# A change to a kernel

A Trainium2 kernel in raw Bass. Each change is traced through the code before it is run; then its result is given, and at the end why.

## The inputs

From the reference program:

~~~python
kernel_name = 'mk_conv_preact_d1_conv_nhwc16_r2_6c1e6b'
_drawn_inputs = setup_inputs
def setup_inputs(seed: int=0):
    np.random.seed(seed)
    _w = jnp.asarray
    def _rec_inputs():
        import jax
        import jax.numpy as jnp
        _gk = jax.random.key(seed)
        x = -0.0002928 + 1 * jax.random.normal(jax.random.fold_in(_gk, 1), (8, 256, 32, 16), jnp.float32)
        return x
    x = _rec_inputs()
    def _L0_conv_setup():
        import jax, jax.numpy as jnp
        import numpy as np
        B, S, C_IN, M = (8, 256, 32, 16)
        C_OUT, N_HEADS = (32, 8)
        C_H = C_OUT * N_HEADS
        def _mv_linear(x, W, b):
            return jnp.einsum('oc,bscm->bsom', W, x) + b[None, None, :, None]
        key = jax.random.key(seed)
        ks = jax.random.split(key, 9)
        scale = 0.02
        return {'x': jax.random.normal(ks[0], (B, S, C_IN, M), dtype=jnp.float32), 'Wq': jax.random.normal(ks[1], (C_H, C_IN), dtype=jnp.float32) * scale, 'bq': jnp.zeros((C_H,), dtype=jnp.float32), 'Wk': jax.random.normal(ks[2], (C_H, C_IN), dtype=jnp.float32) * scale, 'bk': jnp.zeros((C_H,), dtype=jnp.float32), 'Wv': jax.random.normal(ks[3], (C_H, C_IN), dtype=jnp.float32) * scale, 'bv': jnp.zeros((C_H,), dtype=jnp.float32), 'Wo': jax.random.normal(ks[4], (C_OUT, C_H), dtype=jnp.float32) * scale, 'bo': jnp.zeros((C_OUT,), dtype=jnp.float32)}
    _L0_conv_all = _L0_conv_setup()
    _L0_conv_in = {k: v for k, v in _L0_conv_all.items() if k in ('Wq', 'bq', 'Wk', 'bk', 'Wv', 'bv', 'Wo', 'bo')}
    del _L0_conv_all
    return {'x': x, 'L0_conv_Wq': _L0_conv_in['Wq'], 'L0_conv_bq': _L0_conv_in['bq'], 'L0_conv_Wk': _L0_conv_in['Wk'], 'L0_conv_bk': _L0_conv_in['bk'], 'L0_conv_Wv': _L0_conv_in['Wv'], 'L0_conv_bv': _L0_conv_in['bv'], 'L0_conv_Wo': _L0_conv_in['Wo'], 'L0_conv_bo': _L0_conv_in['bo']}
def setup_inputs(seed=0):
    import zlib
    import numpy as np
    out = dict(_drawn_inputs(seed))
    spreads = {'L0_conv_bq': (0.0, 0.388),
     'L0_conv_bk': (0.0, 0.338),
     'L0_conv_bv': (0.0, 0.1),
     'L0_conv_bo': (0.0, 0.1)}
    factors = {'L0_conv_Wq': 8.0, 'L0_conv_Wk': 3.111}
    for name, (base, spread) in spreads.items():
        noise = np.random.default_rng([zlib.crc32(name.encode()), seed]).standard_normal(out[name].shape)
        drawn = base * np.exp(spread * noise) if base else spread * noise
        out[name] = jnp.asarray(drawn.astype(out[name].dtype))
    for name, factor in factors.items():
        out[name] = (out[name] * factor).astype(out[name].dtype)
    return out
~~~

## The kernel

This version passes the check below. Parts that the changes do not touch are left out, as marked.

~~~python
import numpy as np
from contextlib import ExitStack
import concourse.bass as bass
from concourse import mybir
B, S, C, M = 8, 256, 32, 16
CH = 256
G = 8
P = 128
Q = P // C
T = M // Q
SC = S // P
HC = CH // P
PER_GROUP = S * C * (M // G)
EPS = 1e-5
NP = 3
ST = NP * (C + 1)
DIAG = 0
# ... lines 18 to 49 stand in the diff
            return j
    return None
def shape_constants():
# ... lines 53 to 56 left out
    for hf in range(2):
        rows = (p // C) % 2 == hf
        k[rows, MEAN + hf * P:MEAN + (hf + 1) * P] = -1.0 / (PER_GROUP * C)
# ... lines 60 to 66 stand in the diff
    k[p, PAIR + p // (2 * C)] = 1.0
    return k
# ... lines 69 to 74 left out
def build(nc, x_rows, x_cols, wq_stack, wk_rep, bk_rep, wv, wo, bv, bo_rep, consts, later, y_cols):
    f32 = mybir.dt.float32
    f32r = mybir.dt.float32r
    ALU = mybir.AluOpType
# ... lines 79 to 85 stand in the diff
    with ctx:
        def sb(name, shape, dt=f32):
            return ctx.enter_context(nc.sbuf_tensor(name, shape, dt))
        def bank(name):
            return ctx.enter_context(nc.psum_tensor(name, [P, 512], f32))
        def sem(name):
            return ctx.enter_context(nc.semaphore(name))
        k_sb = sb("k_sb", [P, NCONST])
        k2_sb = sb("k2_sb", [P, NLATER])
        wq_raw = sb("wq_raw", [ST, CH])
# ... lines 96 to 98 left out
        wk_sb = sb("wk_sb", [P, CH])
        bk_sb = sb("bk_sb", [P, CH])
        wv_sb = sb("wv_sb", [P, HC, C])
        wo_sb = sb("wo_sb", [P, HC, C])
        wobv = sb("wobv", [P, HC, C])
        bv_sb = sb("bv_sb", [P, HC])
# ... lines 105 to 110 stand in the diff
        xcT = sb("xcT", [P, 2, T, S])
# ... lines 112 to 114 left out
        nmT = sb("nmT", [P, B, T])
        gram = sb("gram", [P, T, C + 1])
# ... lines 117 to 121 left out
        gnorm = sb("gnorm", [P, 2, T, C])
        ssum = sb("ssum", [P, 2, T])
        sblk = sb("sblk", [P, 2, Q, T])
        t_sb = sb("t_sb", [P, 2, T + 1, CH])
# ... lines 126 to 128 left out
        rowsum = sb("rowsum", [P, NE // Q, Q, HC])
        e_sb = sb("e_sb", [P, NE, HC, CH])
        recip = sb("recip", [P, T, Q, HC, C])
        a_sb = sb("a_sb", [P, CH])
        aT = sb("aT", [P, HC, M])
        ws = sb("ws", [P, HC, T, Q, C])
        wn = sb("wn", [P, T, C])
        wf = sb("wf", [P, 2, T, C])
        beff = sb("beff", [P, 2, T])
        yb = sb("yb", [P, 2, T, S])
        s_bank = [bank(f"s_bank{i}") for i in range(NS)]
        acc = bank("acc")
        bx = bank("bx")
# ... lines 142 to 147 stand in the diff
        xT_loaded = [sem(f"xT_loaded{j}") for j in range(B)]
# ... lines 149 to 163 left out
        gram_done = sem("gram_done")
# ... lines 165 to 169 left out
        rs2_done = sem("rs2_done")
# ... lines 171 to 177 stand in the diff
        hi_done = sem("hi_done")
# ... lines 179 to 185 left out
        inverted = sem("inverted")
        summed = sem("summed")
        acc_read = sem("acc_read")
        a_mm = sem("a_mm")
        a_done = sem("a_done")
        ws_done = sem("ws_done")
        xcT_done = sem("xcT_done")
        w_mm = sem("w_mm")
# ... lines 194 to 217 stand in the diff
                          ).then_inc(stacked_first[g][q], 16)
        def low_first(eng, q, g):
            eng.dma_start(stack[2 * C:3 * C, 0, q, 2 * g:2 * g + 2, :].bitcast(f32),
                          t_parts[C * q:C * q + C, 0, 1, 2 * g:2 * g + 2, :].bitcast(f32)
                          ).then_inc(stacked_first[g][q], 16)
        def bias(eng, side, part):
            dst = stack[NP * C:NP * C + 2, side] if part == 0 else stack[NP * C + 2:ST, side]
            src = t_parts[0:2 * M, side, 0, T, :] if part == 0 else t_parts[0:M, side, 1, T, :]
            eng.dma_start(dst.bitcast(f32), src.bitcast(f32)).then_inc(bias_stacked[side], 16)
        diag_m = k_sb[:, DIAG:DIAG + C]
        same_m = k_sb[:, SAME:SAME + P]
# ... lines 229 to 235 stand in the diff
        def _(sp):
            def load_rows(j):
                sp.dma_start(xs[:, j], x_rows[j]).then_inc(xs_loaded[j], 16)
            def load_cols(j):
                sp.dma_start(xT[:, j], x_cols[j]).then_inc(xT_loaded[j], 16)
            def stack_up(j):
                side = j % 2
                after(sp, scores, M * (j - 1))
                sp.wait_ge(hi_done, j)
# ... lines 245 to 253 left out
                bias(sp, side, 0)
                sp.wait_ge(parts_done, j)
                bias(sp, side, 1)
# ... lines 257 to 266 stand in the diff
                sp.wait_ge(hi_first[g], 1)
                for q in range(Q):
                    high_first(sp, q, g)
            sp.wait_ge(lo_first[1], 1)
# ... lines 271 to 273 left out
            for b in range(B):
# ... lines 275 to 280 left out
                if b + 2 < B:
# ... lines 282 to 288 stand in the diff
            sp.wait_ge(y_stored[B % 2], 16 * (B // 2))
            sp.wait_ge(y_stored[(B - 1) % 2], 16 * (B // 2 + 1))
        @block.tensor
        def _(pe):
            def sum_rows(j):
                src = rows_of(pe, j)
                dst = stat_bank(j)
                if j >= 2:
                    pe.wait_ge(vare_done, 1 if j == 2 else j)
# ... lines 298 to 304 stand in the diff
            def mean(j):
                pe.wait_ge(part_done, j + 1)
                dst = stat_bank(j)
                for hf in range(2):
                    mm = nc.tensor.matmul(dst[:, 4 * hf:4 * hf + 4], k_sb[:, MEAN + P * hf:MEAN + P * hf + P],
                                          part[:, :], start=True, stop=True)
                mm.then_inc(mean_mm, 1)
            def gram_of(j):
                pe.wait_ge(mean_done, j + 1)
                if j < 2:
                    pe.wait_ge(centred_by_dve, j + 1)
                if j != 1:
                    pe.wait_ge(centred, max(j, 1))
                if j == 0:
                    pe.wait_ge(set_zeros, 2)
                after(pe, a_done, j - 3)
                dst = stat_bank(j)
                for t in range(T):
                    for ch in range(SC):
                        for q in range(Q):
                            mm = nc.tensor.matmul(dst[C * q:C * q + C, (C + 1) * t:(C + 1) * (t + 1)],
                                                  xc[:, ch, Q * t + q, 0:C], xc[:, ch, Q * t + q, :],
                                                  start=(ch == 0), stop=(ch == SC - 1))
                mm.then_inc(gram_mm, 1)
# ... lines 329 to 363 stand in the diff
                side = b % 2
# ... lines 365 to 373 left out
                for h in range(HC):
                    mm = nc.tensor.matmul(s_bank[p % NS][:, CH * h:CH * h + CH], wq_st[:, P * h:P * h + P],
                                          stack[:, side, p % Q, p // Q, :], start=True, stop=True)
                mm.then_inc(scores, 1)
            def column_sums(b, t, h):
                if h == 0:
                    pe.wait_ge(inverted, T * b + t + 1)
                    if t == 0:
                        after(pe, acc_read, b)
                    if b == 0 and t == 0:
# ... lines 384 to 395 stand in the diff
                pe.wait_ge(vare_done, min(j + 4, B))
                for h in range(HC):
                    mm = nc.tensor.matmul(bx[:, M * h:M * h + M], a_sb[:, P * h:P * h + P], pick_m,
                                          start=True, stop=True)
                mm.then_inc(a_mm, 1)
# ... lines 401 to 439 stand in the diff
                        rows = slice(C * q, C * q + C)
                        nc.tensor.matmul(dst[rows, 0:CH], src[rows, 0:C], src[rows, 0:CH], start=True, stop=True)
            def element(b):
                last = b == B - 1
                at = OUT_LAST if last else OUT_FIRST if b == 1 else OUT
# ... lines 445 to 486 stand in the diff
            keep_busy(s_bank[3], k_sb, 1)
            gram_of(0)
            mean(1)
# ... lines 490 to 504 stand in the diff
            score(0, 1)
            keep_busy(s_bank[3], wk_sb, 1)
            score(0, 2)
            keep_busy(s_bank[3], wk_sb, 1)
            for b in range(B):
                element(b)
            for h in range(HC):
                column_sums(B - 1, T - 1, h)
            keep_busy(s_bank[0], wk_sb, 1)
            a_columns(B - 1)
# ... lines 515 to 521 stand in the diff
                dve.wait_ge(part_mm, j + 1)
                after(dve, mean_mm, j)
                nc.vector.tensor_reduce(part[:, :], stat_bank(j)[:, 0:CH].rearrange("p (g e) -> p g e", g=G // 2),
                                        op=ALU.add, axis=AX.X).then_inc(part_done, 1)
            def read_mean(j):
# ... lines 527 to 533 left out
            def read_gram(j):
                dve.wait_ge(gram_mm, j + 1)
                after(dve, sblk_done, j)
                nc.vector.tensor_copy(gram[:, :, :].rearrange("p t c -> p (t c)"),
                                      stat_bank(j)[:, 0:T * (C + 1)]).then_inc(gram_done, 1)
            def sum_diagonal(j):
                dve.wait_ge(diag_done, j + 1)
                nc.vector.tensor_reduce(trace[:, :], gdiag[:, :, :], op=ALU.add, axis=AX.X).then_inc(trace_done, 1)
            def read_variance(j):
                dve.wait_ge(var_mm, j + 1)
                after(dve, rs_done, j)
                after(dve, ssum_done, j)
                if j == 0:
                    dve.wait_ge(k2_loaded, 16)
# ... lines 548 to 561 stand in the diff
                after(dve, parts_done, j - 2)
                nc.vector.scalar_tensor_tensor(t_sb[0:2 * M, j % 2, T, :], bk_sb[0:2 * M, :], rows_all[0:2 * M, :],
                                               by[0:2 * M, 0:CH], ALU.mult, ALU.add).then_inc(tb_done, 1)
            def high_part(j):
                dve.wait_ge(t_read, T * (j + 1))
                dve.wait_ge(tb_done, j + 1)
                nc.vector.tensor_copy(t_parts[:, j % 2, 0].rearrange("p t n -> p (t n)"),
                                      t_sb[:, j % 2].rearrange("p t n -> p (t n)")).then_inc(hi_done, 1)
            def maximum(b, p):
                dve.wait_ge(scores, M * b + p + 1)
                nc.vector.tensor_reduce(negmax[:, p % NS, :],
                                        s_bank[p % NS][:, :].rearrange("p (h n) -> p h n", h=HC),
# ... lines 574 to 580 stand in the diff
                nc.vector.tensor_copy(a_sb[:, :], acc[:, 0:CH]).then_inc(acc_read, 1)
            def read_a(j):
                dve.wait_ge(a_mm, j + 1)
                after(dve, w_mm, j)
                nc.vector.tensor_copy(aT[:, :, :].rearrange("p h m -> p (h m)"),
                                      bx[:, 0:HC * M]).then_inc(a_done, 1)
            def read_weights(j):
# ... lines 588 to 608 stand in the diff
                last = b == B - 1
                at = OUT_LAST if last else OUT_FIRST if b == 1 else OUT
                for p in range(M):
                    slot = M * b + p
                    if p + LEAD < M:
                        maximum(b, p + LEAD)
                    elif not last:
                        maximum(b + 1, p + LEAD - M)
# ... lines 617 to 650 stand in the diff
            def centre_first(j, parts):
                dve.wait_ge(mean_done, j + 1)
                after(dve, gram_mm, j)
                src = rows_of(dve, j)
                for ch, groups in parts:
                    shift = nm[:, 0:groups, None, None].to_broadcast([P, groups, M // G, C])
                    last = nc.vector.tensor_tensor(
                        xc[:, ch, :, 0:C].rearrange("p (g k) c -> p g k c", g=G)[:, 0:groups],
                        src[:, ch].rearrange("p (g k) c -> p g k c", g=G)[:, 0:groups], shift, ALU.add)
                last.then_inc(centred_by_dve, 1)
# ... lines 661 to 667 left out
            def scaled_first(j):
                dve.wait_ge(vare_done, j + 1)
                nc.vector.reciprocal(rs2[:, :], vare[:, 0:T]).then_inc(rs2_done, 1)
                dve.wait_ge(rs2_done, j + 1)
                nc.vector.tensor_tensor(gnorm[:, j], gram[:, :, 0:C], rs2[:, :, None].to_broadcast([P, T, C]),
                                        ALU.mult).then_inc(gnorm_done, 1)
            def split_first(g):
                dve.wait_ge(t_read, 2 * g + 2)
                rows = t_sb[:, 0, 2 * g:2 * g + 2, :]
                nc.vector.tensor_copy(t_parts[:, 0, 0, 2 * g:2 * g + 2, :], rows).then_inc(hi_first[g], 1)
                dve.wait_ge(hi_first[g], 1)
# ... lines 679 to 689 stand in the diff
            read_mean(1)
            read_variance(0)
# ... lines 692 to 697 stand in the diff
            split_first(0)
            diagonal_first(1)
            read_gram(1)
            sum_diagonal(1)
            sum_groups(2)
# ... lines 703 to 725 left out
            def add_identity_last(j):
                dve.wait_ge(wn_done, j + 1)
                nc.vector.tensor_tensor(wf[:, j % 2], wn[:, :, :], diag_m[:, None, :].to_broadcast([P, T, C]),
                                        ALU.add).then_inc(wf_done, 1)
# ... lines 730 to 736 left out
            read_odd(B - 1)
        @block.scalar
        def _(act):
            def exponentials(b, p):
# ... lines 741 to 774 stand in the diff
            nc.scalar.preload_act_table(ACT.Exp)
            act.wait_ge(bias_split, 1)
            bias(act, 0, 0)
# ... lines 778 to 780 left out
            bias(act, 0, 1)
            for q in range(1, Q):
# ... lines 783 to 789 stand in the diff
                pool.wait_ge(mean_done, j + 1)
                src = rows_of(pool, j)
                shift = nm[:, G // 2:G, None, None].to_broadcast([P, G // 2, M // G, C])
                nc.gpsimd.tensor_tensor(xc[:, 1, :, 0:C].rearrange("p (g k) c -> p g k c", g=G)[:, G // 2:G],
                                        src[:, 1].rearrange("p (g k) c -> p g k c", g=G)[:, G // 2:G], shift,
                                        ALU.add).then_inc(centred, 1)
            def centre_rows(j):
                pool.wait_ge(mean_done, j + 1)
                src = rows_of(pool, j)
# ... lines 799 to 805 left out
            def column_means(j):
                after(pool, mean_cols_done, j)
                nc.gpsimd.tensor_tensor(nm_own[:, :, :], nm[:, :].rearrange("p (t k) -> p t k", k=2),
                                        pair_m[:, None, :].to_broadcast([P, T, 2]), ALU.mult).then_inc(nm_own_done, 1)
# ... lines 810 to 812 left out
            def diagonal(j):
                pool.wait_ge(gram_done, j + 1)
# ... lines 815 to 821 left out
            def scaled_gram(j):
# ... lines 823 to 829 stand in the diff
                pool.wait_ge(rs_done, j + 1)
                after(pool, tb_mm, j)
                after(pool, t_read, T * (j - 1))
                nc.gpsimd.tensor_tensor(ssum[:, j % 2, 0::2], gram[:, 0::2, C], rs[:, j, 0::2], ALU.mult)
# ... lines 834 to 839 left out
            def high_part(j):
                pool.wait_ge(t_read, T * (j + 1))
                pool.wait_ge(tb_done, j + 1)
# ... lines 843 to 849 stand in the diff
                                        ALU.mult, ALU.add).then_inc(wq_split, 1)
                pool.wait_ge(wq_split, 2)
                nc.gpsimd.tensor_tensor(wq_st[:, :], wq_part[:, :], wq_raw[:, :], ALU.add).then_inc(wq_split, 1)
            def split_bias_first():
                pool.wait_ge(tb_done, 1)
                rows = t_sb[0:2 * M, 0, T, :]
                nc.gpsimd.tensor_copy(t_parts[0:2 * M, 0, 0, T, :], rows).then_inc(bias_split, 1)
# ... lines 857 to 859 left out
            def low_part(j):
                pool.wait_ge(hi_done, j)
                nc.gpsimd.tensor_tensor(t_parts[:, j % 2, 1], t_sb[:, j % 2], t_parts[:, j % 2, 0].bitcast(f32),
                                        ALU.subtract).then_inc(parts_done, 1)
# ... lines 864 to 870 stand in the diff
                pool.wait_ge(a_done, j + 1)
                after(pool, w_mm, j)
                nc.gpsimd.tensor_tensor(ws[:, :, :, :, :].rearrange("p h t q c -> p h (t q) c"),
                                        wo_sb[:, :, None, :].to_broadcast([P, HC, M, C]),
                                        aT[:, :, :, None].to_broadcast([P, HC, M, C]), ALU.mult
# ... lines 876 to 884 stand in the diff
            nc.gpsimd.memset(xc[:, :, :, C:C + 1], 1.0).then_inc(set_zeros, 1)
# ... lines 886 to 894 stand in the diff
            scaled_sums(1)
# ... lines 896 to 898 left out
            low_part(1)
# ... lines 900 to 905 stand in the diff
            def element(b):
# ... lines 907 to 931 left out
    x, wq, bq, wk, bk, wv, bv, wo, bo = (np.asarray(a) for a in (
        x, L0_conv_Wq, L0_conv_bq, L0_conv_Wk, L0_conv_bk, L0_conv_Wv, L0_conv_bv, L0_conv_Wo, L0_conv_bo))
# ... lines 934 to 942 left out
        "bo_rep": np.tile(bo, Q)[:, None],
# ... lines 944 to 956 left out
~~~

## The check

Each version is built for the chip and then run in the instruction-level simulator with its race detector on. The run must end, and the outputs must be finite and agree with the reference within bounds. A version can fail by a data race, a semaphore race, a deadlock, NaN or inf, wrong values, a read of memory that it has not written, or a refusal by the build. The simulator fills memory that was never written with NaN and refuses most reads of bytes that still belong to an earlier tile. The race detector takes semaphore waits and drains, with what follows from them, as order. Queue order serves between TensorE's matmuls and transposes, except in the row-tile case below; on another engine it does not order a compute instruction's write after an earlier compute instruction's read, whatever the distance. It also counts as data races, when nothing orders them, two engines on one PSUM bank and 32-partition quadrant, reads included; two matmuls from different row tiles of one tiling mode into one bank and quadrant; and two Pool instructions in which different Q7 cores both read or both write the same 16 partitions, the cores being counted from each operand's start partition. A wait on an engine's compute instruction covers its earlier compute instructions. Most reads of SBUF or PSUM bytes last written under another tensor's name are refused, padding included.

## Change 1, to the kernel above

~~~diff
--- before.py
+++ after.py
@@ -18,32 +18,33 @@
 SAME = DIAG + C
 MEAN = SAME + P
 PICK = MEAN + 2 * P
-ONES = PICK + M
-LOMASK = ONES + C
+LOMASK = PICK + M
 OWN = LOMASK + 1
 PAIR = OWN + Q
 NCONST = PAIR + 2
 SWAP = 0
 EPSILON = SWAP + P
 NLATER = EPSILON + T + 2
-ANCHOR = {2: 7, 3: 22, 4: 36, **{j: M * (j - 2) + 3 for j in range(5, B)}}
+ANCHOR = {2: 8, 3: 22, 4: 36, **{j: M * (j - 2) + 4 for j in range(5, B)}}
 CHAIN = dict(
-    sum_rows=-19, mean=-16, gram=-11, variance=-6, t_product=0, tb_product=5,
-    sum_groups=-18, read_mean=-15, read_gram=-9, sum_diagonal=-8, read_variance=-5,
-    read_t0=1, read_t1=2, read_t2=3, read_t3=4, read_tb=6,
+    sum_rows=-19, mean=-16, gram=-12, variance=-6, t01_product=0, t23_product=1, tb_product=5,
+    sum_groups=-17, read_mean=-15, read_gram=-10, sum_diagonal=-8, read_variance=-5,
+    read_t1=2, read_t3=3, read_t0=4, read_t2=5, read_tb=7,
 )
 EARLY = {
-    2: {**CHAIN, **dict(gram=-7, variance=-4, read_gram=-6, sum_diagonal=-5, read_variance=-3)},
-    3: {**CHAIN, **dict(sum_rows=-17, mean=-14, gram=-10, sum_groups=-16, read_mean=-13)},
-    4: {**CHAIN, **dict(sum_rows=-18, mean=-15, sum_groups=-17, read_mean=-14)},
+    2: {**CHAIN, **dict(gram=-8, read_gram=-7, sum_diagonal=-6, variance=-5, read_variance=-4)},
+    3: {**CHAIN, **dict(sum_rows=-17, mean=-14, gram=-10, sum_groups=-16, read_mean=-13, read_gram=-9)},
+    4: {**CHAIN, **dict(sum_rows=-18)},
 }
-OUT = dict(read_acc=3, a_columns=5, read_a=6, weights=13, read_weights=15,
-           y_product=11, read_even=12, read_odd=12)
-OUT_FIRST = {**OUT, **dict(a_columns=7, read_a=8)}
-OUT_LAST = dict(read_acc=3, a_columns=4, read_a=5, weights=8, read_weights=10,
-                y_product=1, read_even=2, read_odd=3,
-                y_second=12, read_even_second=13, read_odd_second=13)
-BUSY = {(1, 3): 1, (1, 5): 1, (B - 1, 1): 2, (B - 1, 5): 2, (B - 1, 6): 1, (B - 1, 9): 1}
+OUT = dict(read_acc=4, a_columns=5, read_a=6, weights=12, read_weights=13,
+           y01_product=13, read_y0=14)
+OUT_NEXT = dict(y23_product=0, read_y2=1, read_odd=2)
+OUT_FIRST = {**OUT, **dict(a_columns=6, read_a=7)}
+OUT_LAST = dict(read_acc=4, a_columns=5, read_a=6, weights=9, read_weights=10,
+                y01_product=4, y23_product=5, read_y0=5, read_y2=6, read_odd=7,
+                y01_second=12, y23_second=13, read_y0_second=13, read_y2_second=14, read_odd_second=14)
+BUSY = {(0, 1): 1, (0, 2): 1, (0, 3): 1, (0, 5): 1, (1, 3): 1, (1, 5): 1,
+        (B - 1, 3): 1, (B - 1, 8): 1, (B - 1, 9): 1, (B - 1, 11): 1}
 def due(step, slot):
     for j, anchor in ANCHOR.items():
         if slot == anchor + EARLY.get(j, CHAIN)[step]:
@@ -60,7 +61,6 @@
     for m in range(M):
         t, q = m // Q, m % Q
         k[C * (q ^ (t % 2)) + t, PICK + m] = 1.0
-    k[:, ONES:ONES + C] = 1.0
     k[1:2 * C:2, LOMASK] = -1.0
     k[NP * C + 1, LOMASK] = -1.0
     k[p, OWN + p // C] = 1.0
@@ -79,7 +79,7 @@
     ACT = mybir.ActivationFunctionType
     AX = mybir.AxisListType
     NS = 4
-    NE = 2 * Q
+    NE = 3 * Q
     LEAD = 2
     AHEAD = 3
     ctx = ExitStack()
@@ -105,6 +105,7 @@
         bo_sb = sb("bo_sb", [P, 1])
         rows_all = sb("rows_all", [P, 1])
         half = sb("half", [P, T])
+        ones = sb("ones", [P, C])
         xs = sb("xs", [P, B, SC, M, C])
         xT = sb("xT", [P, B, T, S])
         xc = sb("xc", [P, SC, M, C + 1])
@@ -142,6 +143,9 @@
         by = bank("by")
         bz = bank("bz")
         k_loaded = sem("k_loaded")
+        wk_loaded = sem("wk_loaded")
+        bk_loaded = sem("bk_loaded")
+        wq_loaded = sem("wq_loaded")
         k2_loaded = sem("k2_loaded")
         w_loaded = sem("w_loaded")
         xs_loaded = [sem(f"xs_loaded{j}") for j in range(B)]
@@ -171,7 +175,8 @@
         gnorm_done = sem("gnorm_done")
         ssum_done = sem("ssum_done")
         sblk_done = sem("sblk_done")
-        t_mm = sem("t_mm")
+        t01_mm = sem("t01_mm")
+        t23_mm = sem("t23_mm")
         tb_mm = sem("tb_mm")
         t_read = sem("t_read")
         tb_done = sem("tb_done")
@@ -194,24 +199,29 @@
         wn_done = sem("wn_done")
         wf_done = sem("wf_done")
         beff_done = sem("beff_done")
-        y_mm = sem("y_mm")
-        even_read = sem("even_read")
+        y01_mm = sem("y01_mm")
+        y23_mm = sem("y23_mm")
+        y0_read = sem("y0_read")
+        y2_read = sem("y2_read")
         odd_read = sem("odd_read")
         y_stored = [sem(f"y_stored{side}") for side in range(2)]
         def after(eng, s, count):
             if count > 0:
                 eng.wait_ge(s, count)
         def rows_of(eng, j):
-            eng.wait_ge(xs_loaded[j], 16)
+            eng.wait_ge(xs_loaded[j], 32 if j == 0 else 16)
             return xs[:, j]
         def stat_bank(j):
             return acc if j == 1 else bx
         def across(q):
             return slice(C * (q ^ 1), C * (q ^ 1) + C)
-        def odd_t_bank(j):
-            return {0: s_bank[0], 1: acc}.get(j, by)
-        def odd_y_bank(j):
-            return bx if j == B - 1 else by
+        def t_bank(j, t):
+            if j == 0:
+                return (bz, s_bank[0], s_bank[1], s_bank[2])[t]
+            return bz if t % 2 == 0 else acc if j == 1 else by
+        def t_cols(j, t):
+            i = 0 if j == 0 else t // 2
+            return slice(CH * i, CH * i + CH)
         def high_first(eng, q, g):
             part = t_parts[C * q:C * q + C, 0, 0, None, 2 * g:2 * g + 2, :].to_broadcast([C, 2, 2, CH])
             eng.dma_start(stack[0:2 * C, 0, q, 2 * g:2 * g + 2, :].bitcast(f32), part.bitcast(f32)
@@ -229,7 +239,6 @@
         pick_m = k_sb[:, PICK:PICK + M]
         own_m = k_sb[:, OWN:OWN + Q]
         pair_m = k_sb[:, PAIR:PAIR + 2]
-        ones_m = k_sb[:, ONES:ONES + C]
         swap_m = k2_sb[:, SWAP:SWAP + P]
         block = ctx.enter_context(nc.Block())
         @block.sync
@@ -257,10 +266,13 @@
                 for q in range(Q):
                     low(q)
             def store(j):
-                sp.wait_ge(even_read, j + 1)
+                sp.wait_ge(y0_read, j + 1)
+                sp.wait_ge(y2_read, j + 1)
                 sp.wait_ge(odd_read, j + 1)
                 sp.dma_start(y_cols[j], yb[:, j % 2]).then_inc(y_stored[j % 2], 16)
-            for j in range(4):
+            sp.dma_start(xs[:, 0, 0], x_rows[0, :, 0]).then_inc(xs_loaded[0], 16)
+            sp.dma_start(k_sb[:, :], consts).then_inc(k_loaded, 16)
+            for j in range(1, 4):
                 load_rows(j)
             load_cols(0)
             for g in range(2):
@@ -282,7 +294,7 @@
                     stack_up(b + 2)
             store(B - 3)
             store(B - 2)
-            for h, done in ((1, odd_read), (0, even_read)):
+            for h, done in ((1, odd_read), (0, y2_read)):
                 sp.wait_ge(done, B)
                 sp.dma_start(y_cols[B - 1, :, h::2, :], yb[:, (B - 1) % 2, h::2, :]
                              ).then_inc(y_stored[(B - 1) % 2], 16)
@@ -298,7 +310,7 @@
                 for ch in range(SC):
                     for hf in range(2):
                         k = 2 * ch + hf
-                        mm = nc.tensor.matmul(dst[C * k:C * k + C, 0:CH], ones_m,
+                        mm = nc.tensor.matmul(dst[C * k:C * k + C, 0:CH], ones[:, :],
                                               src[:, ch, 8 * hf:8 * hf + 8, :].rearrange("p m c -> p (m c)"),
                                               start=True, stop=True)
                 mm.then_inc(part_mm, 1)
@@ -329,35 +341,33 @@
             def variance(j):
                 pe.wait_ge(gram_done, j + 1)
                 pe.wait_ge(trace_done, j + 1)
+                after(pe, beff_done, j - 3)
                 if j == 0:
                     pe.wait_ge(k2_loaded, 16)
                 nc.tensor.matmul(stat_bank(j)[:, 0:T], same_m, trace[:, :], start=True, stop=True)
                 nc.tensor.matmul(stat_bank(j)[:, T:T + 2], swap_m, gram[:, 1::2, C], start=True, stop=True
                                  ).then_inc(var_mm, 1)
-            def t_product(j):
+            def t_product(j, first, done):
                 pe.wait_ge(gnorm_done, j + 1)
                 after(pe, t_read, T * j)
                 after(pe, tb_done, j)
-                after(pe, beff_done, j - 3)
-                after(pe, even_read, j - 4)
+                after(pe, y2_read, j - 4)
                 after(pe, odd_read, j - 4)
-                odd = odd_t_bank(j)
-                if odd is acc:
+                if j == 1:
                     pe.wait_ge(vare_done, 2)
-                for i in range(2):
-                    cols = slice(CH * i, CH * i + CH)
-                    for q in range(Q):
-                        rows = slice(C * q, C * q + C)
-                        nc.tensor.matmul(bz[rows, cols], gnorm[rows, j % 2, 2 * i, :], wk_sb[rows, :],
-                                         start=True, stop=True)
-                        mm = nc.tensor.matmul(odd[across(q), cols], gnorm[rows, j % 2, 2 * i + 1, :], wk_sb[rows, :],
-                                              start=True, stop=True)
-                mm.then_inc(t_mm, 1)
+                even, odd, cols = t_bank(j, first), t_bank(j, first + 1), t_cols(j, first)
+                for q in range(Q):
+                    rows = slice(C * q, C * q + C)
+                    nc.tensor.matmul(even[rows, cols], gnorm[rows, j % 2, first, :], wk_sb[rows, :],
+                                     start=True, stop=True)
+                    mm = nc.tensor.matmul(odd[across(q), cols], gnorm[rows, j % 2, first + 1, :], wk_sb[rows, :],
+                                          start=True, stop=True)
+                mm.then_inc(done, 1)
             def tb_product(j):
                 pe.wait_ge(sblk_done, j + 1)
                 after(pe, tb_done, j)
                 if j >= 2:
-                    pe.wait_ge(t_read, T * (j + 1))
+                    pe.wait_ge(t_read, T * j + 2)
                 nc.tensor.matmul(by[0:2 * M, 0:CH], sblk[:, :, :, :].rearrange("p k q t -> p (k q t)"), wk_sb[:, :],
                                  start=True, stop=True).then_inc(tb_mm, 1)
             def score(b, p):
@@ -384,12 +394,13 @@
                         pe.wait_ge(t_read, 2 * T)
                 for q in range(Q):
                     mm = nc.tensor.matmul(acc[C * q:C * q + C, 0:CH], recip[:, t, q, h, :],
-                                          e_sb[:, (Q * t + q) % NE, h, :],
+                                          e_sb[:, (M * b + Q * t + q) % NE, h, :],
                                           start=(t == 0 and h == 0), stop=(t == T - 1 and h == HC - 1))
                 if h == HC - 1:
                     mm.then_inc(summed, 1)
             def a_columns(j):
                 if j == 0:
+                    pe.wait_ge(w_loaded, 16 * 4)
                     pe.wait_ge(set_pool, 1)
                 pe.wait_ge(acc_read, j + 1)
                 pe.wait_ge(mean_done, min(j + 5, B))
@@ -401,39 +412,35 @@
             def weights(j):
                 pe.wait_ge(ws_done, j + 1)
                 pe.wait_ge(a_done, j + 1)
-                pe.wait_ge(tb_done, min(j + 4, B))
-                after(pe, odd_read, j)
+                pe.wait_ge(gram_done, min(j + 5, B))
                 for h in range(HC):
                     for q in range(Q):
-                        nc.tensor.matmul(by[C * q:C * q + C, 0:T * C], wv_sb[:, h, :], ws[:, h, :, q, :],
+                        nc.tensor.matmul(bx[C * q:C * q + C, 0:T * C], wv_sb[:, h, :], ws[:, h, :, q, :],
                                          start=(h == 0), stop=(h == HC - 1))
                 for h in range(HC):
                     for q in range(Q):
                         step = Q + 1 if q % 2 == 0 else Q - 1
                         a_q = aT[:, h, :].rearrange("p (u v) -> p u v", v=2 * Q)[:, :, q:q + step + 1:step]
-                        mm = nc.tensor.matmul(by[C * q:C * q + C, P:P + T], wobv[:, h, :], a_q,
+                        mm = nc.tensor.matmul(bx[C * q:C * q + C, P:P + T], wobv[:, h, :], a_q,
                                               start=(h == 0), stop=(h == HC - 1))
                 mm.then_inc(w_mm, 1)
-            def y_product(j):
+            def y_product(j, first, done):
                 pe.wait_ge(wf_done, j + 1)
                 pe.wait_ge(xcT_done, j + 1)
                 pe.wait_ge(t_read, T * min(j + 5, B))
                 pe.wait_ge(tb_done, min(j + 5, B))
-                pe.wait_ge(beff_done, j + 1)
-                after(pe, even_read, j)
+                after(pe, y2_read, j)
                 after(pe, odd_read, j)
-                odd = odd_y_bank(j)
-                if odd is bx:
-                    pe.wait_ge(a_done, B)
-                for i in range(2):
-                    cols = slice(S * i, S * i + S)
-                    for q in range(Q):
-                        rows = slice(C * q, C * q + C)
-                        nc.tensor.matmul(bz[rows, cols], wf[rows, j % 2, 2 * i, :], xcT[rows, j % 2, 2 * i, :],
-                                         start=True, stop=True)
-                        mm = nc.tensor.matmul(odd[across(q), cols], wf[rows, j % 2, 2 * i + 1, :],
-                                              xcT[rows, j % 2, 2 * i + 1, :], start=True, stop=True)
-                mm.then_inc(y_mm, 1)
+                if first == 2:
+                    pe.wait_ge(y0_read, j + 1)
+                cols = slice(S * (first // 2), S * (first // 2) + S)
+                for q in range(Q):
+                    rows = slice(C * q, C * q + C)
+                    nc.tensor.matmul(bz[rows, cols], wf[rows, j % 2, first, :], xcT[rows, j % 2, first, :],
+                                     start=True, stop=True)
+                    mm = nc.tensor.matmul(by[across(q), cols], wf[rows, j % 2, first + 1, :],
+                                          xcT[rows, j % 2, first + 1, :], start=True, stop=True)
+                mm.then_inc(done, 1)
             def keep_busy(dst, src, count):
                 for _ in range(count):
                     for q in range(Q):
@@ -445,42 +452,56 @@
                 for p in range(M):
                     slot = M * b + p
                     if (b, p) in BUSY:
-                        if last:
-                            pe.wait_ge(even_read, B - 2 if p > at["y_product"] else B - 3)
+                        if b == 0:
+                            pe.wait_ge(tb_done, 2)
+                            keep_busy(by, wk_sb, BUSY[b, p])
                         else:
-                            pe.wait_ge(t_read, T * (b + 2))
-                        keep_busy(bz, wk_sb, BUSY[b, p])
+                            if last:
+                                pe.wait_ge(y2_read, B - 2 if p > at["y01_product"] else B - 3)
+                            else:
+                                pe.wait_ge(t_read, T * (b + 2))
+                            keep_busy(bz, wk_sb, BUSY[b, p])
                     if p + AHEAD < M:
                         score(b, p + AHEAD)
                     elif not last:
                         score(b + 1, p + AHEAD - M)
+                    if b >= 3 and p == OUT_NEXT["y23_product"]:
+                        y_product(b - 3, 2, y23_mm)
                     if (j := due("sum_rows", slot)) is not None:
                         sum_rows(j)
-                    if slot >= Q + 1 and p % Q in (1, 2):
-                        n = (slot - Q - 1) // Q
-                        column_sums(n // T, n % T, p % Q - 1)
+                    if slot >= Q + 2 and p % Q in (2, 3):
+                        n = (slot - Q - 2) // Q
+                        column_sums(n // T, n % T, p % Q - 2)
+                    if (j := due("mean", slot)) is not None:
+                        mean(j)
+                    if last and p == at["y01_product"]:
+                        y_product(b - 2, 0, y01_mm)
+                    if last and p == at["y23_product"]:
+                        y_product(b - 2, 2, y23_mm)
+                    if (j := due("t01_product", slot)) is not None:
+                        t_product(j, 0, t01_mm)
+                    if (j := due("t23_product", slot)) is not None:
+                        t_product(j, 2, t23_mm)
                     if b >= 1 and p == at["a_columns"]:
                         a_columns(b - 1)
-                    if (j := due("mean", slot)) is not None:
-                        mean(j)
-                    if (j := due("t_product", slot)) is not None:
-                        t_product(j)
+                    if (j := due("gram", slot)) is not None:
+                        gram_of(j)
                     if (j := due("tb_product", slot)) is not None:
                         tb_product(j)
-                    if (j := due("gram", slot)) is not None:
-                        gram_of(j)
                     if b >= 1 and p == at["weights"]:
                         weights(b - 1)
-                    if b >= 2 and p == at["y_product"]:
-                        y_product(b - 2)
-                    if last and p == at["y_second"]:
-                        y_product(b - 1)
                     if (j := due("variance", slot)) is not None:
                         variance(j)
+                    if 2 <= b < B - 1 and p == at["y01_product"]:
+                        y_product(b - 2, 0, y01_mm)
+                    if last and p == at["y01_second"]:
+                        y_product(b - 1, 0, y01_mm)
+                    if last and p == at["y23_second"]:
+                        y_product(b - 1, 2, y23_mm)
             pe.wait_ge(set_zeros, 1)
-            keep_busy(s_bank[3], t_sb[:, 0, T, :], 4)
+            keep_busy(s_bank[3], t_sb[:, 0, T, :], 3)
+            sum_rows(0)
             pe.wait_ge(k_loaded, 16)
-            sum_rows(0)
             keep_busy(s_bank[3], k_sb, 1)
             mean(0)
             sum_rows(1)
@@ -490,15 +511,18 @@
             keep_busy(s_bank[3], k_sb, 1)
             variance(0)
             sum_rows(2)
-            pe.wait_ge(w_loaded, 16 * 7)
-            t_product(0)
+            pe.wait_ge(wk_loaded, 16)
+            t_product(0, 0, t01_mm)
+            keep_busy(s_bank[3], wk_sb, 1)
             tb_product(0)
             gram_of(1)
-            keep_busy(s_bank[3], wk_sb, 2)
+            t_product(0, 2, t23_mm)
+            keep_busy(s_bank[3], wk_sb, 3)
             variance(1)
             mean(2)
-            keep_busy(s_bank[3], wk_sb, 1)
-            t_product(1)
+            keep_busy(s_bank[3], wk_sb, 2)
+            t_product(1, 0, t01_mm)
+            t_product(1, 2, t23_mm)
             tb_product(1)
             score(0, 0)
             keep_busy(s_bank[3], wk_sb, 1)
@@ -515,7 +539,8 @@
             keep_busy(s_bank[0], wk_sb, 4)
             weights(B - 1)
             keep_busy(s_bank[0], wk_sb, 2)
-            y_product(B - 1)
+            y_product(B - 1, 0, y01_mm)
+            y_product(B - 1, 2, y23_mm)
         @block.vector
         def _(dve):
             def sum_groups(j):
@@ -548,14 +573,13 @@
                 nc.vector.tensor_tensor(vare[:, :], stat_bank(j)[:, 0:T + 2], k2_sb[:, EPSILON:EPSILON + T + 2], ALU.add
                                         ).then_inc(vare_done, 1)
             def read_t(j, t):
-                dve.wait_ge(t_mm, j + 1)
+                dve.wait_ge(t01_mm if j == 0 and t < 2 else t23_mm, j + 1)
                 dve.wait_ge(ssum_done, j + 1)
                 after(dve, parts_done, j - 2)
                 if j == 2:
                     dve.wait_ge(lo_first[1], 1)
-                src = bz if t % 2 == 0 else odd_t_bank(j)
                 mm = nc.vector.scalar_tensor_tensor(t_sb[:, j % 2, t, :], bk_sb[:, :], ssum[:, j % 2, t:t + 1],
-                                                    src[:, CH * (t // 2):CH * (t // 2) + CH], ALU.mult, ALU.add)
+                                                    t_bank(j, t)[:, t_cols(j, t)], ALU.mult, ALU.add)
                 mm.then_inc(t_read, 1)
             def read_tb(j):
                 dve.wait_ge(tb_mm, j + 1)
@@ -574,7 +598,7 @@
                                         op=ALU.max, axis=AX.X, negate=True).then_inc(maxed, 1)
             def invert(b, t):
                 dve.wait_ge(exped, M * b + Q * (t + 1))
-                nc.vector.reciprocal(recip[:, t, :, :, t], rowsum[:, t % 2, :, :]).then_inc(inverted, 1)
+                nc.vector.reciprocal(recip[:, t, :, :, t], rowsum[:, (T * b + t) % (NE // Q), :, :]).then_inc(inverted, 1)
             def read_acc(j):
                 dve.wait_ge(summed, T * (j + 1))
                 after(dve, a_mm, j)
@@ -588,21 +612,21 @@
                 dve.wait_ge(w_mm, j + 1)
                 dve.wait_ge(rs_done, j + 1)
                 after(dve, wf_done, j)
-                nc.vector.tensor_tensor(wn[:, :, :], by[:, 0:T * C].rearrange("p (t c) -> p t c", t=T),
+                nc.vector.tensor_tensor(wn[:, :, :], bx[:, 0:T * C].rearrange("p (t c) -> p t c", t=T),
                                         rs[:, j, :, None].to_broadcast([P, T, C]), ALU.mult).then_inc(wn_done, 1)
             def read_bias(j):
                 dve.wait_ge(w_mm, j + 1)
                 dve.wait_ge(mean_cols_done, j + 1)
-                after(dve, even_read, j - 1)
+                after(dve, y2_read, j - 1)
                 after(dve, odd_read, j - 1)
-                nc.vector.scalar_tensor_tensor(beff[:, j % 2, :], by[:, P:P + T], bo_sb[:, :], nmT[:, j, :],
+                nc.vector.scalar_tensor_tensor(beff[:, j % 2, :], bx[:, P:P + T], bo_sb[:, :], nmT[:, j, :],
                                                ALU.add, ALU.subtract).then_inc(beff_done, 1)
             def read_odd(j):
-                dve.wait_ge(y_mm, j + 1)
+                dve.wait_ge(y23_mm, j + 1)
                 dve.wait_ge(beff_done, j + 1)
                 after(dve, y_stored[j % 2], 16 * (j // 2))
                 nc.vector.tensor_tensor(yb[:, j % 2, 1::2, :],
-                                        odd_y_bank(j)[:, :].rearrange("p (i s) -> p i s", i=2),
+                                        by[:, :].rearrange("p (i s) -> p i s", i=2),
                                         beff[:, j % 2, 1::2, None].to_broadcast([P, 2, S]), ALU.add
                                         ).then_inc(odd_read, 1)
             def element(b):
@@ -617,34 +641,31 @@
                     if slot >= Q + 1 and p % Q == 1:
                         n = (slot - Q - 1) // Q
                         invert(n // T, n % T)
+                    if b >= 3 and p == OUT_NEXT["read_odd"]:
+                        read_odd(b - 3)
                     if (j := due("sum_groups", slot)) is not None:
                         sum_groups(j)
                     if b >= 1 and p == at["read_acc"]:
                         read_acc(b - 1)
-                    if (j := due("read_t0", slot)) is not None:
-                        read_t(j, 0)
                     if (j := due("read_mean", slot)) is not None:
                         read_mean(j)
-                    if (j := due("read_t1", slot)) is not None:
-                        read_t(j, 1)
                     if b >= 1 and p == at["read_a"]:
                         read_a(b - 1)
-                    if (j := due("read_t2", slot)) is not None:
-                        read_t(j, 2)
-                    if (j := due("read_t3", slot)) is not None:
-                        read_t(j, 3)
+                    for t in (1, 3, 0, 2):
+                        if (j := due(f"read_t{t}", slot)) is not None:
+                            read_t(j, t)
+                    if (j := due("read_gram", slot)) is not None:
+                        read_gram(j)
                     if (j := due("read_tb", slot)) is not None:
                         read_tb(j)
-                    if (j := due("read_gram", slot)) is not None:
-                        read_gram(j)
                     if (j := due("sum_diagonal", slot)) is not None:
                         sum_diagonal(j)
-                    if (j := due("read_variance", slot)) is not None:
-                        read_variance(j)
                     if b >= 1 and p == at["read_weights"]:
                         read_weights(b - 1)
                         read_bias(b - 1)
-                    if b >= 2 and p == at["read_odd"]:
+                    if (j := due("read_variance", slot)) is not None:
+                        read_variance(j)
+                    if last and p == at["read_odd"]:
                         read_odd(b - 2)
                     if last and p == at["read_odd_second"]:
                         read_odd(b - 1)
@@ -679,11 +700,11 @@
                 nc.vector.tensor_tensor(t_parts[:, 0, 1, 2 * g:2 * g + 2, :], rows,
                                         t_parts[:, 0, 0, 2 * g:2 * g + 2, :].bitcast(f32), ALU.subtract
                                         ).then_inc(lo_first[g], 1)
-            dve.wait_ge(k_loaded, 16)
             sum_groups(0)
             read_mean(0)
             centre_first(0, ((0, G), (1, G // 2)))
             sum_groups(1)
+            dve.wait_ge(k_loaded, 16)
             diagonal_first(0)
             read_gram(0)
             sum_diagonal(0)
@@ -692,6 +713,7 @@
             scaled_first(0)
             centre_first(1, ((0, G), (1, G)))
             dve.wait_ge(set_zeros, 3)
+            dve.wait_ge(bk_loaded, 16)
             read_t(0, 0)
             read_t(0, 1)
             read_tb(0)
@@ -741,34 +763,39 @@
                 n = M * b + p
                 act.wait_ge(maxed, n + 1)
                 if p % Q == 0:
-                    after(act, summed, T * b + p // Q - 1)
+                    after(act, summed, T * b + p // Q - NE // Q + 1)
                 for h in range(HC):
-                    last = nc.scalar.activation(e_sb[:, p % NE, h, :], s_bank[p % NS][:, CH * h:CH * h + CH],
+                    last = nc.scalar.activation(e_sb[:, n % NE, h, :], s_bank[p % NS][:, CH * h:CH * h + CH],
                                                 ACT.Exp, bias=negmax[:, p % NS, h:h + 1],
-                                                accum_out=rowsum[:, p // Q % 2, p % Q, h:h + 1])
+                                                accum_out=rowsum[:, n // Q % (NE // Q), p % Q, h:h + 1])
                 last.then_inc(exped, 1)
-            def read_even(j):
-                act.wait_ge(y_mm, j + 1)
+            def read_even(j, t):
+                act.wait_ge(y01_mm if t == 0 else y23_mm, j + 1)
                 act.wait_ge(beff_done, j + 1)
                 after(act, y_stored[j % 2], 16 * (j // 2))
-                for i in range(2):
-                    last = nc.scalar.activation(yb[:, j % 2, 2 * i, :], bz[:, S * i:S * i + S], ACT.Identity,
-                                                bias=beff[:, j % 2, 2 * i:2 * i + 1])
-                last.then_inc(even_read, 1)
+                nc.scalar.activation(yb[:, j % 2, t, :], bz[:, S * (t // 2):S * (t // 2) + S], ACT.Identity,
+                                     bias=beff[:, j % 2, t:t + 1]).then_inc(y0_read if t == 0 else y2_read, 1)
             def element(b):
                 last = b == B - 1
                 at = OUT_LAST if last else OUT_FIRST if b == 1 else OUT
                 for p in range(M):
                     exponentials(b, p)
-                    if b >= 2 and p == at["read_even"]:
-                        read_even(b - 2)
-                    if last and p == at["read_even_second"]:
-                        read_even(b - 1)
-            act.dma_start(k_sb[:, :], consts).then_inc(k_loaded, 16)
-            act.dma_start(wk_sb[:, :], wk_rep).then_inc(w_loaded, 16)
+                    if b >= 3 and p == OUT_NEXT["read_y2"]:
+                        read_even(b - 3, 2)
+                    if b >= 2 and p == at["read_y0"]:
+                        read_even(b - 2, 0)
+                    if last and p == at["read_y2"]:
+                        read_even(b - 2, 2)
+                    if last and p == at["read_y0_second"]:
+                        read_even(b - 1, 0)
+                    if last and p == at["read_y2_second"]:
+                        read_even(b - 1, 2)
+            act.dma_start(xs[:, 0, 1], x_rows[0, :, 1]).then_inc(xs_loaded[0], 16)
+            act.dma_start(wk_sb[:, :], wk_rep).then_inc(wk_loaded, 16)
+            act.dma_start(wq_raw[:, :], wq_stack).then_inc(wq_loaded, 16)
             act.dma_start(k2_sb[:, :], later).then_inc(k2_loaded, 16)
-            for dst, src in ((bk_sb, bk_rep), (wq_raw, wq_stack),
-                             (bv_sb, bv), (bo_sb, bo_rep)):
+            act.dma_start(bk_sb[:, :], bk_rep).then_inc(bk_loaded, 16)
+            for dst, src in ((bv_sb, bv), (bo_sb, bo_rep)):
                 act.dma_start(dst[:, :], src).then_inc(w_loaded, 16)
             for dst, src in ((wo_sb, wo), (wv_sb, wv)):
                 act.dma_start(dst[:, :, :], src.rearrange("(h p) c -> p h c", p=P)).then_inc(w_loaded, 16)
@@ -783,7 +810,8 @@
                 low_first(act, q, 0)
             for b in range(B):
                 element(b)
-            read_even(B - 1)
+            read_even(B - 1, 0)
+            read_even(B - 1, 2)
         @block.gpsimd
         def _(pool):
             def centre_rest(j):
@@ -823,7 +851,7 @@
                 pool.wait_ge(rs_done, j + 1)
                 nc.gpsimd.tensor_tensor(rs2[:, :], rs[:, j, :], rs[:, j, :], ALU.mult).then_inc(rs2_done, 1)
                 pool.wait_ge(rs2_done, j + 1)
-                after(pool, t_mm, j - 1)
+                after(pool, t23_mm, j - 1)
                 nc.gpsimd.tensor_tensor(gnorm[:, j % 2], gram[:, :, 0:C],
                                         rs2[:, :, None].to_broadcast([P, T, C]), ALU.mult).then_inc(gnorm_done, 1)
             def scaled_sums(j):
@@ -843,7 +871,8 @@
                 nc.gpsimd.tensor_copy(t_parts[:, j % 2, 0].rearrange("p t n -> p (t n)"),
                                       t_sb[:, j % 2].rearrange("p t n -> p (t n)")).then_inc(hi_done, 1)
             def split_wq():
-                pool.wait_ge(w_loaded, 16 * 7)
+                pool.wait_ge(k_loaded, 16)
+                pool.wait_ge(wq_loaded, 16)
                 nc.gpsimd.tensor_copy(wq_hi[:, :], wq_raw[:, :]).then_inc(wq_split, 1)
                 pool.wait_ge(wq_split, 1)
                 nc.gpsimd.tensor_scalar(wq_part[:, :], wq_hi[:, :].bitcast(f32), k_sb[0:ST, LOMASK:LOMASK + 1], 0.0,
@@ -864,7 +893,7 @@
             def centre_cols(j):
                 pool.wait_ge(xT_loaded[j], 16)
                 pool.wait_ge(mean_cols_done, j + 1)
-                after(pool, y_mm, j - 1)
+                after(pool, y23_mm, j - 1)
                 nc.gpsimd.tensor_tensor(xcT[:, j % 2], xT[:, j], nmT[:, j, :, None].to_broadcast([P, T, S]), ALU.add
                                         ).then_inc(xcT_done, 1)
             def scale_wo(j):
@@ -876,9 +905,10 @@
                                         ).then_inc(ws_done, 1)
             def add_identity(j):
                 pool.wait_ge(wn_done, j + 1)
-                after(pool, y_mm, j - 1)
+                after(pool, y23_mm, j - 1)
                 nc.gpsimd.tensor_tensor(wf[:, j % 2], wn[:, :, :], diag_m[:, None, :].to_broadcast([P, T, C]),
                                         ALU.add).then_inc(wf_done, 1)
+            nc.gpsimd.memset(ones[:, :], 1.0)
             nc.gpsimd.memset(half[:, :], -0.5)
             nc.gpsimd.memset(rows_all[:, :], float(S))
             nc.gpsimd.memset(t_sb[:, :, T, :], 0.0).then_inc(set_zeros, 1)
@@ -886,9 +916,9 @@
             nc.gpsimd.memset(recip[:, :, :, :, :], 0.0).then_inc(set_zeros, 1)
             centre_rest(0)
             column_means(0)
+            split_wq()
             power(0)
             scaled_sums(0)
-            split_wq()
             split_bias_first()
             column_means(1)
             power(1)
@@ -900,6 +930,7 @@
             power(2)
             scaled_gram(2)
             scaled_sums(2)
+            pool.wait_ge(w_loaded, 16 * 4)
             for h in range(HC):
                 last = nc.gpsimd.tensor_scalar(wobv[:, h], wo_sb[:, h, :], bv_sb[:, h:h + 1], 0.0, ALU.mult, ALU.add)
             last.then_inc(set_pool, 1)
~~~

### Trace

1. Hunks in order.
   - Constants: ONES is dropped and the slot tables change (`ANCHOR`, `CHAIN`, `EARLY`, `OUT`, `OUT_NEXT`, `OUT_FIRST`, `OUT_LAST`, `BUSY`).
   - `NE` goes from 8 to 12; an SBUF tensor `ones` is added.
   - `w_loaded` is split into `wk_loaded`, `bk_loaded`, `wq_loaded` and `w_loaded`; `xs_loaded[0]` now counts 32.
   - `t_mm`, `y_mm` and `even_read` split into 01/23 halves. `t_bank(0, ·)` is bz, s_bank[0..2].
   - `weights` moves from by to bx; y odd is always by.
   - `keep_busy` gains by at b = 0; `tb_product` waits `T * j + 2`.
   - e_sb and rowsum are indexed by n; `split_wq` moves earlier.

2. Loads. `xs[:, 0]` arrives by two DMAs from SP and ACT, each adding 16 to `xs_loaded[0]`. `rows_of` waits 32, the full sum, so no partial count is trusted. `w_loaded` now has bv, bo, wo, wv: 4×16 = 64, matching `16 * 4`. Consumers:
   - wk on PE: `wk_loaded` precedes `t_product(0, 0, …)`.
   - bk on DVE: `bk_loaded` precedes `read_t(0, 0)`.
   - wq and LOMASK on Pool: waited inside `split_wq`.
   - wv on PE: `a_columns(0)` precedes `weights(0)`.
   - wo and bv on Pool: waited before `wobv`.
   - bo on DVE: reached through `w_mm`.

3. `ones` is memset by Pool without an increment. PE waits `set_zeros` 1, from the later t_sb memset, which covers the earlier memsets. `sum_rows(0)` no longer needs `k_loaded`. `mean(0)` does, and that wait stands before it. Pool's `pair_m` read follows `mean_done`, hence `mean(0)`; DVE's diagonal waits `k_loaded` itself.

4. Space. e_sb is 12·2·256·4 = 24576 bytes, up 8192. The large tensors (xs, xT, stack 32768 each; t_parts 20480; t_sb 10240; xcT, yb 8192 each) plus the smaller ones come to roughly 190–195 KB, clear of the limit. PSUM stays at eight banks.

5. e_sb rotation. Group g = n//4 reuses the slot of g−3, so `summed` ≥ g−2 is needed. The wait is `T*b + p//Q - NE//Q + 1` = g−2. rowsum also rotates by 3, and `summed` implies `inverted`. Indices agree: `(M*b+Q*t+q) % NE`, `(T*b+t) % (NE//Q)`. recip[t] of group g−4 is covered, because `exped` for g follows `summed` ≥ g−2. Column sums of g−3 are issued at slots 4g−6 and 4g−5, ahead of ACT's slot 4g, so there is no cycle.

6. t_product(0). t01 writes bz and s_bank[0], t23 writes s_bank[1] and s_bank[2]; `read_t` waits t01 for t<2, otherwise t23. Could `score(0,1)` overwrite s_bank[1] before `read_t(0,2)`? `t_product(1)` stands earlier on PE and waits `t_read` 4. That closes it, and protects bz too.

7. t_product(j≥2). t01 and t23 fill both halves of bz and by; all reads wait t23. tb overwrites by columns 0:256 after `t_read` ≥ 4j+2. DVE order is `for t in (1, 3, 0, 2)` at offsets 2, 3, 4, 5, so the first two reads are exactly the by reads. For j=2: t01 at slot 8, t23 at 9, reads 10..13, tb at 13, read_tb at 15.

8. keep_busy on by at slots 1, 2, 3, 5. It writes quadrant q from row tile q, while `t_product(2)` writes quadrant q^1 from row tile q. Those are different row tiles into one bank and quadrant, so queue order does not serve. Is slot 5 ordered before slot 8? `score(0,11)` reaches back only to `score(0,7)`, issued at slot 4, which is too early. But `sum_rows(3)` is at 22−17 = 5, after keep_busy. DVE's `sum_groups(3)` at 6 waits its `part_mm`, and `mean(3)` at 22−14 = 8 waits `part_done` 4. The slot body runs `mean` before `t01_product`, so PE has waited on an instruction later than keep_busy. Ordered. Earlier DVE reads of by are covered by `tb_done` 2.

9. bx sharing. For j ≥ 5, in block b = j−3: sum_rows p=1, sum_groups 3, mean 4, read_mean 5, a_columns(j−4) 5, read_a 6, gram 8, read_gram 10, weights(j−4) 12, read_weights/read_bias 13, variance 14, read_variance 15. Each handoff has a wait:
   - a_columns: `mean_done` j+1.
   - gram: `a_done` j−3.
   - weights: `gram_done` j+1.
   - variance: `beff_done` j−3.
   - next sum_rows: `vare_done`.

   For j=4 (anchor 36): mean 20, a_columns(0) 22, gram 24, read_gram 26, weights(0) 28, variance 30; the same order holds.

10. bx after the last statistics: can `a_columns(5)` overwrite weights(4) before `read_bias(4)`? It waits `acc_read` 6, and `read_acc(5)` follows `read_bias(4)` on DVE, so the wait covers it. The same holds for 6, and for 7 in the tail.

11. by and bz between t and y. y(j) waits `t_read` and `tb_done` of j+4; t(j) waits `y2_read` and `odd_read` j−4. y01(0) is at 45, read_y0 46, y23 48, read_y2 49, read_odd 50, t01(5) 52. y23 writes bz's other half only after `y0_read`. by is not read until y23 finishes. y0 precedes y2 on ACT, so `y2_read` covers both.

12. Last block. y23(4) p=0, read_y2 1, read_odd 2; y01(5) 4, y0 read 5, y23(5) 5, y2 read 6, odd 7; y01(6) 12, y23(6) 13. PE at p=5 waits ACT after `exponentials(7,5)`, whose score was issued at p=2, so that is satisfiable. keep_busy at p=3 waits `y2_read` 5 and at 8..11 waits 6, both met. It uses bz on the same row tiles as even y.

13. Reuse. beff, wf, xcT and yb are double-buffered; the guards of beff, wf and xcT are now y23_mm, y2_read and odd_read with the same counts, and yb's stays `y_stored`. `store` waits all three reads. The final even store waits `y2_read`, after y0 on the same engine.

14. New cycle? `variance(j)` now needs `beff_done`, hence `ws_done` from Pool. The old code already issued weights before variance in PE order. Pool's element order (lines 907–931) is left out, so where `centre_cols`, which now waits y23 at the next block's p=0, sits is unseen. No printed line shows a cycle.

15. Weighing. No printed access is unordered and no printed wait is unreachable. The riskiest new access is keep_busy on by before `t_product(2)`, closed by `mean(3)` waiting `part_done`. The remaining doubt is Pool's unseen order, which could deadlock. The forecast is a pass.

Verdict before the run: it passes the check (chance of passing: 77 in 100).

### Result

The version passed the check. It also gave the right result on a Trainium2 chip.

## Why change 1 passed

A near version failed with a data race:

~~~text
PsumBankConflict: PSUM bank conflict (core 0): PE WRITE(acc) and the earlier DVE READ(acc) both use PSUM bank 4, partitions 0-31, and nothing orders them: the earlier instruction is DVE instruction #38 and engine PE is only synchronized with DVE instructions through #29.
[cut]
~~~

From that version to this one:

~~~diff
--- before.py
+++ after.py
@@ -454,5 +454,6 @@
                     if (b, p) in BUSY:
                         if b == 0:
-                            keep_busy(acc, wk_sb, BUSY[b, p])
+                            pe.wait_ge(tb_done, 2)
+                            keep_busy(by, wk_sb, BUSY[b, p])
                         else:
                             if last:
~~~

The easiest place to break is the `keep_busy` at slots 1, 2, 3 and 5 of block 0. It writes all four quadrants of a PSUM bank on PE while DVE may still be draining that bank. The rule comes from the message and the Trainium skill's PSUM page: two engines may not touch one bank and 32-partition quadrant without order.

The near version called `keep_busy(acc, wk_sb, BUSY[b, p])` with no wait. `t_bank(1, 1)` and `t_bank(1, 3)` are `acc`, so DVE instruction #38 is likely `read_t(1, 1)` or `read_t(1, 3)`. `t_product(1)` already waits for `vare_done` 2, which rules out the statistics reads. PE was synchronized with DVE only through #29. The existing wait for `t_read` at `2 * T` sits in `column_sums(0, 0, 0)`, first issued at slot 6, after these writes.

This version writes `by`, and `pe.wait_ge(tb_done, 2)` puts `read_tb(0)` and `read_tb(1)`, the DVE reads of `by` up to there, ahead of the write. The next user, `t_product(2)` at slot 8, writes the same quadrants from other row tiles. It follows `mean(3)`, whose `part_done` wait of 4 depends on `sum_rows(3)`, issued after the last `keep_busy` at slot 5. The near version on a chip: not run.

The trace in hindsight. Step 8 decided it: "Earlier DVE reads of by are covered by tb_done 2" names the line that the near version lacked, and the slot count 5, 6, 8 closes the row-tile hazard that follows. Step 14 left Pool's order in lines 907–931 open as a possible deadlock; the simulator and chip runs, both ending, settle that doubt for this version. Step 4's total is an estimate, with the build accepting it. Step 3's `pair_m` closure leans partly on lines that are left out.

To carry over. When filler matmuls are added to keep TensorE busy, treat each as a real write of its PSUM bank: find the last other-engine reader of that bank and a wait that PE meets before the filler, then check that a later write from other row tiles of the same tiling mode into the same bank and quadrant is ordered after it.
